# A change to a kernel

A Trainium2 kernel in raw Bass. Each change is traced through the code before it is run; then its result is given, and at the end why.

## The inputs

From the reference program:

~~~python
kernel_name = 'mk_decoder_preln_d1_seqx_r4_1e4f9d'
~~~

The reference program's inputs, by name, type and shape:

~~~text
x: float32 [2, 512, 1024]
ctx_4096: float32 [2, 1024, 1024]
L0_attn_q_codes: int32 [1024, 4096]
L0_attn_q_scales: float32 [8, 4096]
L0_attn_k_codes: int32 [1024, 1024]
L0_attn_k_scales: float32 [8, 1024]
L0_attn_v_codes: int32 [1024, 1024]
L0_attn_v_scales: float32 [8, 1024]
L0_attn_o_codes: int32 [4096, 1024]
L0_attn_o_scales: float32 [32, 1024]
L0_xattn_x1_scale: float32 [1]
L0_xattn_x1_zp: float32 [1]
L0_xattn_x2_scale: float32 [1]
L0_xattn_x2_zp: float32 [1]
L0_ffn_weight: float32 [1024, 1024]
~~~

## The kernel

This version passes the check below. Parts that the changes do not touch are left out, as marked.

~~~python
from contextlib import ExitStack
import numpy as np
import concourse.bass as bass
from concourse import mybir
ALU = mybir.AluOpType
ACT = mybir.ActivationFunctionType
AX_X = mybir.AxisListType.X
F32 = mybir.dt.float32
F16 = mybir.dt.float16
BF16 = mybir.dt.bfloat16
I32 = mybir.dt.int32
P = 128
B, S, D = 2, 512, 1024
NH, NKV, HD, GS = 32, 8, 128, 128
RF = NH // NKV
TT = B * S // P
TB = S // P
KB = D // P
CTX = 1024
NB = D // S
# ... lines 21 to 24 left out
QMAX = 255.0
Q_MID = 128.0
ROUND = 1.5 * 2.0 ** 23
H_UP = 2.0 ** 10
W_UP = 2.0 ** 12
P_UP = 2.0 ** 15
O_UP = 2.0 ** 6
F_UP = 2.0 ** 14
PIECE = 512
CHUNK = 8 * PIECE
KV_CHUNKS = 4
KV_TILES = 8 * KV_CHUNKS
# ... lines 37 to 39 left out
SLOTS = B * RF
N_SLOTS = NKV * SLOTS
O_LAG = TB + 1
# ... lines 43 to 51 left out
def slot_pieces(i, first, last):
    out, at = [], 0
    for s in range(SLOTS):
# ... lines 55 to 57 left out
            if s == i and not (what[0] == "Q" and s < RF and first):
                out.append((at, what))
            at += 1
# ... lines 61 to 66 stand in the diff
SCORE_AT = {3: 0, 2: 512, 0: 896, 1: 1024}
SCORE_COL = {3: 0, 2: 1, 0: 2, 1: 3}
PROB_UNITS = [[(0, 0)], [(1, 0), (3, 384)], [(2, 0)]]
PROB_AT = {0: 0, 1: 512, 3: 896, 2: 1024}
PROB_W = 1280
UNIT_AT = [0, 512, 1024]
UNIT_W = [512, 512, 256]
def build(nc, x_in, ctx_in, codes, scales, q_scalars, ffn_w, rope_cos, rope_sin, ident_in, mask_in, out):
    with ExitStack() as ctx:
        def sb(name, shape, dt):
            return ctx.enter_context(nc.sbuf_tensor(name, shape, dt))
        def psum(name):
            return ctx.enter_context(nc.psum_tensor(name, [P, 2, 512], F32))
        def sem(name):
            return ctx.enter_context(nc.semaphore(name))
        x_acc = sb("x_acc", [P, TT, D], F32)
        hT = sb("hT", [P, 2, KB, TT * P], F16)
        k_sb = sb("k_sb", [P, NKV, 2, B * S], F16)
        v_sb = sb("v_sb", [P, NKV, 2, TT, HD], F16)
        w_a = sb("w_a", [P, 2, CHUNK], F16)
        w_b = sb("w_b", [P, 2, CHUNK], F16)
        ao = sb("ao", [P, B, RF, 2, S], F16)
        prob = sb("prob", [P, PROB_W], F32)
        probT = sb("probT", [P, 2, PROB_W], F16)
        q_sb = sb("q_sb", [P, 2, S], F16)
        rot = sb("rot", [P, S], F32)
        swapped = sb("swapped", [P, S], F32)
        cos_t = sb("cos_t", [P, S], F32)
        sin_t = sb("sin_t", [P, S], F32)
        stage_c = sb("stage_c", [P, 2, PIECE], I32)
        stage_s = sb("stage_s", [P, 2, PIECE], F32)
        ident = sb("ident", [P, P], F32)
        ident_b = sb("ident_b", [P, P], BF16)
        mask_b = sb("mask_b", [P, P], BF16)
        stats = sb("stats", [P, 2, 6], F32)
        mean_var = sb("mean_var", [P, 2], F32)
        root = sb("root", [P, 4], F32)
        neg_max = sb("neg_max", [P, 4], F32)
# ... lines 105 to 124 stand in the diff
        const_cast = sem("const_cast")
        stage_landed = [sem(f"stage_landed{r}") for r in range(2)]
# ... lines 127 to 139 left out
        proj_read = sem("proj_read")
# ... lines 141 to 153 left out
        pv_done = sem("pv_done")
        ao_hi = sem("ao_hi")
        ao_ready = sem("ao_ready")
        o_done = sem("o_done")
# ... lines 158 to 164 stand in the diff
        col_summed = sem("col_summed")
# ... lines 166 to 171 stand in the diff
        wf_split = sem("wf_split")
        x1_normed = sem("x1_normed")
        x1_scaled = sem("x1_scaled")
        x1_shifted = sem("x1_shifted")
        i1_ready = sem("i1_ready")
# ... lines 177 to 180 left out
        x2_ready = sem("x2_ready")
        h3_ready = sem("h3_ready")
# ... lines 183 to 185 left out
        ffn_done = sem("ffn_done")
        y_ready = sem("y_ready")
# ... lines 188 to 190 left out
        ctx_rows = ctx_in.rearrange("b (k p) d -> (b k) p d", p=P)
        wf_rows = ffn_w.rearrange("(k p) d -> k p d", p=P)
        def piece_region(what):
            kind, a, b = what
            return (w_a, (2 * a + b) * PIECE) if kind == "Q" else (w_b, (TB * a + b) * PIECE)
        def body_base(g):
            return g * PER_BODY + BODY_BASE
        def first_and_last(g):
# ... lines 199 to 207 stand in the diff
            def load_piece(n, r):
                sp.dma_start(stage_c[:, r, :], codes[bass.ds(n, 1), :, :].rearrange("a p n -> (a p) n"))\
                    .then_inc(stage_landed[r], 16)
                sp.dma_start(stage_s[:, r, :],
                             scales[bass.ds(n, 1), :].broadcast_to([P, PIECE])).then_inc(stage_landed[r], 16)
            for t in range(TB):
                sp.dma_start(x_acc[:, t, :], x_rows[t]).then_inc(x_landed[t], 16)
            load_piece(0, 0)
            load_piece(1, 1)
            for t in range(TB, TT):
                sp.dma_start(x_acc[:, t, :], x_rows[t]).then_inc(x_landed[t], 16)
            with sp.Fori(1, N_PIECES // 2) as m:
                for r in range(2):
# ... lines 221 to 237 stand in the diff
        def _(pe):
            def three_products(o, stat, mov, first, last):
# ... lines 240 to 242 left out
            def proj_tile(n, r, w_at, stat_is_weight, tok, swait):
                w, col = w_at
                if not (isinstance(n, int) and n < 2):
                    pe.wait_ge(proj_swapped, n - 1)
                    pe.wait_ge(proj_read, n - 1)
# ... lines 248 to 258 left out
            for t in range(TT):
                pe.wait_ge(norm_ready, t + 1)
                for u in range(2):
                    if t >= 1:
                        pe.wait_ge(h_ready, 2 * t - 1 + u)
                    for k in range(4):
                        mm = pe.transpose(probT_ps[:, u, k * P:(k + 1) * P],
# ... lines 266 to 279 left out
            def q_tile(p, i, g):
                h, b = i % RF, i // RF
                if isinstance(g, int) and g == 0:
                    ready = 8 * KV_CHUNKS + 2 * h + 2
                else:
                    base = body_base(g) if h >= 2 else body_base(g - 1)
                    ready = base + (piece_at(("Q", h, 1)) + 1)
                proj_tile(p + KV_TILES, i % 2, (w_a, h * KB * P), True, b * S, (piece_done, ready))
# ... lines 288 to 326 left out
            def o_tile(g, i, k, r):
# ... lines 328 to 336 left out
                for h in range(RF):
                    mm = three_products(out_ps[:, r, :], lambda l: ao[:, b, h, l, tb * P:(tb + 1) * P],
# ... lines 339 to 343 left out
            def wait_out_bank(p, use):
                small = isinstance(p, int)
                if use == 0 and not (small and p < 2):
                    pe.wait_ge(ao_ready, min(p - 1, N_SLOTS) if small else p - 1)
                if use == 1 and not (small and p <= O_LAG):
                    pe.wait_ge(o_added, p * 2 + (-2 * O_LAG))
                if use == 2 and not (small and p < O_LAG):
                    pe.wait_ge(o_added, p * 2 + (1 - 2 * O_LAG))
            def slot(g, i):
                p = g * SLOTS + i
                known = isinstance(p, int)
                prev = (g, i - 1) if i else (g - 1, SLOTS - 1)
                nxt = (g, i + 1) if i < SLOTS - 1 else (g + 1, 0)
                has_prev = not (known and (p == 0 or p > N_SLOTS))
                has_scores = not (known and p >= N_SLOTS)
                has_next = not (known and p >= N_SLOTS - 1)
                has_o = not (known and p < O_LAG)
                if has_prev:
                    turn(p - 1, prev[1], 0)
                    turn(p - 1, prev[1], 1)
                if has_scores:
                    scores(p, i, g, 0)
                    scores(p, i, g, 1)
                if has_prev:
                    turn(p - 1, prev[1], 2)
                if has_o:
                    wait_out_bank(p, 0)
                    o_tile(g, i, 0, out_bank(i, 0))
                if has_scores:
# ... lines 373 to 413 stand in the diff
                i1_ps = probT_ps[:, 0, :].bitcast(BF16)
# ... lines 415 to 420 stand in the diff
                for h in range(NB):
# ... lines 422 to 454 stand in the diff
            act.dma_start(swapped[:, 0:P], mask_in).then_inc(const_landed, 16)
            act.dma_start(cos_t[:, :], rope_cos).then_inc(const_landed, 16)
            act.dma_start(sin_t[:, :], rope_sin).then_inc(const_landed, 16)
            act.dma_start(scal[:, 0:4], q_scalars.broadcast_to([P, 4])).then_inc(scal_landed, 16)
            def root_of(n):
                act.wait_ge(var_ready, n + 1)
                act.activation(root[:, 1:2], root[:, 0:1], ACT.Sqrt).then_inc(root_ready, 1)
            def piece(n, r, region, free=None):
                w, col = region
# ... lines 464 to 468 left out
            def swap(n, r, rope_n):
# ... lines 470 to 473 left out
                act.activation(swapped[64:128, :], proj_ps[0:64, r, :], ACT.Copy).then_inc(proj_swapped, 1)
            def rope_part(n_rope, dst, free=None):
# ... lines 476 to 478 left out
                act.activation(dst, rot[:, :], ACT.Copy).then_inc(rope_hi, 1)
# ... lines 480 to 495 left out
            for n in range(KV_TILES):
# ... lines 497 to 503 left out
                else:
                    act.wait_ge(proj_done, n + 1)
                    act.activation(v_sb[:, (c - 2) * RF:(c - 1) * RF, 0, j, :],
                                   proj_ps[:, n % 2, :].rearrange("p (h d) -> p h d", h=RF), ACT.Copy,
                                   scale=1.0 / (H_UP * W_UP)).then_inc(proj_swapped, 1)
# ... lines 509 to 512 left out
            def probT_part(p, i, u):
                r = (3 * i + u) % 2
                act.wait_ge(t_done, p * 3 + (u + 1))
                if u == 0 and not (isinstance(p, int) and p == 0):
                    act.wait_ge(pv_done, p)
                act.activation(probT[:, 0, UNIT_AT[u]:UNIT_AT[u] + UNIT_W[u]], probT_ps[:, r, 0:UNIT_W[u]],
                               ACT.Copy, scale=P_UP).then_inc(probT_hi, 1)
            def exps(p, i, u):
# ... lines 521 to 524 left out
                for qb, off in SCORE_UNITS[u]:
                    w, c = (qb + 1) * P, SCORE_COL[qb]
                    ins = act.activation(prob[:, SCORE_AT[qb]:SCORE_AT[qb] + w], score_ps[:, r, off:off + w], ACT.Exp,
# ... lines 528 to 534 stand in the diff
                first, last = first_and_last(g)
# ... lines 536 to 541 stand in the diff
                if has_scores:
                    for u in range(3):
                        exps(p, i, u)
                    for at, what in slot_pieces(i, first, last):
                        if what[0] == "O":
                            if first:
                                free = (proj_done, KV_TILES)
                            elif what[1] == 0:
                                free = (o_done, g * 16 + (-4))
                            else:
                                free = (o_done, g * 16)
                        else:
# ... lines 554 to 559 stand in the diff
                if has_prev:
                    pb = pi // RF
                    act.wait_ge(pv_done, p)
                    if not (known and p - 1 < SLOTS):
                        act.wait_ge(o_done, g * 16 + (8 * pb - 8) if i else g * 16 - 12)
                    act.activation(ao[:, pb, pi % RF, 0, :], out_ps[:, (3 * i + 1) % 2, :], ACT.Copy,
# ... lines 566 to 597 stand in the diff
                n_root[0] += 1
            def x1_part(t):
                next_root()
                act.wait_ge(x1_normed, t + 1)
                act.activation(xn[:, t % 2, :], xn[:, t % 2, :], ACT.Identity, scale=scal[:, 4:5],
                               bias=scal[:, 1:2]).then_inc(x1_scaled, 1)
                act.wait_ge(x1_shifted, t + 1)
# ... lines 605 to 612 stand in the diff
            def h3_part(t):
                for u in range(2):
                    act.wait_ge(h3_turned, 2 * t + u + 1)
# ... lines 616 to 631 stand in the diff
                pool.wait_ge(proj_swapped, n + 1)
                pool.tensor_tensor(swapped[:, :], swapped[:, :], sin_t[:, :], ALU.mult).then_inc(sin_done, 1)
            pool.wait_ge(const_landed, 16 * 4)
# ... lines 635 to 641 stand in the diff
                    for qb, col in SCORE_COL.items():
                        at, w = SCORE_AT[qb], (qb + 1) * P
                        ins = pool.tensor_tensor(prob[:, at:at + w], prob[:, at:at + w],
                                                 row_inv[:, col:col + 1].broadcast_to([P, w]), ALU.mult)
                    ins.then_inc(norm_done, 1)
# ... lines 647 to 652 stand in the diff
            def then_own(ins):
                chain[0] += 1
                ins.then_inc(own, 1)
                dve.wait_ge(own, chain[0])
# ... lines 657 to 662 stand in the diff
                then_own(ins)
                then_own(dve.bn_aggr(mean_var[:, :], stats[:, :, :]))
                dve.tensor_scalar(root[:, 0:1], mean_var[:, 1:2], EPS, None, ALU.add).then_inc(var_ready, 1)
                dve.wait_ge(root_ready, n + 1)
                then_own(dve.reciprocal(root[:, 2:3], root[:, 1:2]))
                then_own(dve.scalar_tensor_tensor(root[:, 3:4], root[:, 2:3], root[:, 0:1], root[:, 2:3],
                                                  ALU.mult, ALU.mult))
                then_own(dve.tensor_scalar(root[:, 3:4], root[:, 3:4], -0.5, 1.5, ALU.mult, ALU.add))
                then_own(dve.tensor_tensor(root[:, 3:4], root[:, 3:4], root[:, 2:3], ALU.mult))
            def normalise(dst, src):
                return dve.tensor_scalar(dst, src, mean_var[:, 0:1], root[:, 3:4], ALU.subtract, ALU.mult)
            def piece_scale(n, r):
                dve.wait_ge(stage_landed[r], (n - r) * 16 + 32)
                dve.scalar_tensor_tensor(stage_s[:, r, :], stage_c[:, r, :], -CODE_ZERO, stage_s[:, r, :],
                                         ALU.add, ALU.mult).then_inc(piece_scaled, 1)
            def piece_lo(n, r, region):
                w, col = region
                dve.wait_ge(piece_hi, n + 1)
                dve.scalar_tensor_tensor(w[:, 1, col:col + PIECE], stage_s[:, r, :], W_UP, w[:, 0, col:col + PIECE],
                                         ALU.mult, ALU.subtract).then_inc(piece_done, 1)
            for t in range(TT):
# ... lines 684 to 687 left out
                normalise(hn[:, t % 2, :], x_acc[:, t, :]).then_inc(norm_ready, 1)
# ... lines 689 to 721 left out
            def probT_lo(p, i, u):
                at, w = UNIT_AT[u], UNIT_W[u]
                dve.wait_ge(probT_hi, p * 3 + (u + 1))
                dve.scalar_tensor_tensor(probT[:, 1, at:at + w], probT_ps[:, (3 * i + u) % 2, 0:w], P_UP,
                                         probT[:, 0, at:at + w], ALU.mult, ALU.subtract).then_inc(probT_ready, 1)
            def maxima(p, i, units):
                cols = []
                for u in units:
                    dve.wait_ge(s_done, p * 3 + (u + 1))
                    for qb, off in SCORE_UNITS[u]:
                        c = SCORE_COL[qb]
                        cols.append(c)
                        ins = dve.tensor_reduce(neg_max[:, c:c + 1], score_ps[:, (3 * i + u) % 2, off:off + (qb + 1) * P],
                                                AX_X, ALU.max)
                ins.then_inc(max_raw, 1)
                dve.wait_ge(max_raw, p * 2 + (1 if 0 in units else 2))
                lo, hi = min(cols), max(cols) + 1
                dve.tensor_scalar(neg_max[:, lo:hi], neg_max[:, lo:hi], -SOFT_SCALE, None, ALU.mult)\
                    .then_inc(max_ready, 1)
            def o_add(p, i, k):
                t = (2 * (i - O_LAG) + k) % 16
                tb, nh = TB * (t // 8) + t % 4, (t // 4) % 2
                dve.wait_ge(o_done, p * 2 + (k + 1 - 2 * O_LAG))
# ... lines 745 to 751 stand in the diff
                first, last = first_and_last(g)
                has_prev = not (known and (p == 0 or p > N_SLOTS))
                has_scores = not (known and p >= N_SLOTS)
                has_next = not (known and p >= N_SLOTS - 1)
                has_o = not (known and p < O_LAG)
                if has_prev:
                    probT_lo(p - 1, pi, 0)
                    probT_lo(p - 1, pi, 1)
                if has_scores:
                    maxima(p, i, (0, 1))
                if has_prev:
                    probT_lo(p - 1, pi, 2)
                if has_o:
                    o_add(p, i, 0)
                if has_scores:
                    maxima(p, i, (2,))
                    todo = [(body_base(g) + at, at % 2, piece_region(what)) for at, what in slot_pieces(i, first, last)]
                    for n, r, region in todo[:2]:
                        piece_scale(n, r)
                    dve.wait_ge(exp_done, p * 3 + 3)
                    dve.reciprocal(row_inv[:, :], row_sum[:, :]).then_inc(inv_ready, 1)
                    for k, (n, r, region) in enumerate(todo):
# ... lines 774 to 779 stand in the diff
                    dve.wait_ge(ao_hi, p)
                    dve.scalar_tensor_tensor(ao[:, pi // RF, pi % RF, 1, :], out_ps[:, (3 * i + 1) % 2, :],
                                             O_UP / P_UP, ao[:, pi // RF, pi % RF, 0, :],
                                             ALU.mult, ALU.subtract).then_inc(ao_ready, 1)
# ... lines 784 to 841 stand in the diff
                                  ALU.min, ALU.subtract).then_inc(x1_shifted, 1)
# ... lines 843 to 862 stand in the diff
                    dve.scalar_tensor_tensor(h3_T[:, t % 2, 1, 4 * u:4 * u + 4, :],
# ... lines 864 to 888 stand in the diff
def _stream(q, k, v, o, rows):
    q, k = _pairs_apart(q), _pairs_apart(k)
    def heads(w, h, half):
        t = w[:, h * HD:(h + 1) * HD].reshape(KB, rows, HD)[half * 4:half * 4 + 4]
        return t.transpose(1, 0, 2).reshape(rows, PIECE)
# ... lines 894 to 923 left out
    rows, cols = np.arange(P)[:, None], np.arange(P)[None, :]
# ... lines 925 to 945 left out
~~~

## The check

Each version is built for the chip and then run in the instruction-level simulator with its race detector on. The run must end, and the outputs must be finite and agree with the reference within bounds. A version can fail by a data race, a semaphore race, a deadlock, NaN or inf, wrong values, a read of memory that it has not written, or a refusal by the build. The simulator fills memory that was never written with NaN and refuses most reads of bytes that still belong to an earlier tile. The race detector takes semaphore waits and drains, with what follows from them, as order. Queue order serves between TensorE's matmuls and transposes, except in the row-tile case below; on another engine it does not order a compute instruction's write after an earlier compute instruction's read, whatever the distance. It also counts as data races, when nothing orders them, two engines on one PSUM bank and 32-partition quadrant, reads included; two matmuls from different row tiles of one tiling mode into one bank and quadrant; and two Pool instructions in which different Q7 cores both read or both write the same 16 partitions, the cores being counted from each operand's start partition. A wait on an engine's compute instruction covers its earlier compute instructions. Most reads of SBUF or PSUM bytes last written under another tensor's name are refused, padding included.

## Change 1, to the kernel above

~~~diff
--- before.py
+++ after.py
@@ -61,6 +61,7 @@
     return out
 def piece_at(what, last=False):
     return next(at for s in range(SLOTS) for at, w in slot_pieces(s, False, last) if w == what)
+CTX_GROUPS = B * KB // 4
 PER_BODY = 16
 BODY_BASE = FIRST_PIECES - 4
 SCORE_UNITS = [[(3, 0)], [(2, 0), (0, 384)], [(1, 0)]]
@@ -105,20 +106,32 @@
         row_sum = sb("row_sum", [P, 4], F32)
         row_inv = sb("row_inv", [P, 4], F32)
         scal = sb("scal", [P, 10], F32)
-        hn = ao[:, :, :, :, :].rearrange("p b h l t -> p (b h l t)").bitcast(F32).rearrange("p (r n) -> p r n", r=4)
-        bw_T = k_sb
-        i2 = v_sb[:, :, :, :, :].rearrange("p h l t d -> p (h l t d)").bitcast(BF16).rearrange(
-            "p (b k n) -> p b k n", b=B, k=KB)
-        raw = hT[:, :, :, :].rearrange("p l k t -> p (l k t)").bitcast(F32).rearrange("p (r n) -> p r n", r=8)
-        wa32 = w_a[:, :, :].rearrange("p l n -> p (l n)").bitcast(F32).rearrange("p (r n) -> p r n", r=4)
-        wb32 = w_b[:, :, :].rearrange("p l n -> p (l n)").bitcast(F32).rearrange("p (r n) -> p r n", r=4)
-        xn = wa32[:, 0:2, :]
-        h3 = wa32[:, 2:4, :]
-        cc = wb32[:, 0:2, :]
-        i1 = wb32[:, 2, :].bitcast(BF16).rearrange("p (r n) -> p r n", r=2)
-        i1_T = wb32[:, 3, :].bitcast(BF16).rearrange("p (r k t) -> p r k t", r=2, k=KB)
-        h3_T = hn[:, 0:2, :].bitcast(F16).rearrange("p r (l k t) -> p r l k t", l=2, k=KB)
-        ones_b = stage_s[:, 0, 0:P // 2].bitcast(BF16)
+        ones_b = sb("ones_b", [P, P], BF16)
+        ctx_raw = sb("ctx_raw", [P, S], F32)
+        sums = sb("sums", [P, 8], F32)
+        def words(t, pattern, rows):
+            return t.rearrange(pattern).bitcast(F32).rearrange("p (r n) -> p r n", r=rows)
+        hn = words(ao[:, :, :, :, :], "p b h l t -> p (b h l t)", 4)
+        i2_place = [k_sb[:, :, :, :].bitcast(BF16),
+                    v_sb[:, :, :, :, :].rearrange("p h l t d -> p h l (t d)").bitcast(BF16)]
+        hT32 = words(hT[:, :, :, :], "p l k t -> p (l k t)", 8)
+        wf_raw, wf_sign, wf_out, xn = hT32[:, 0:2, :], hT32[:, 2, :], hT32[:, 3:5, :], hT32[:, 5:7, :]
+        i1 = hT32[:, 7, :].bitcast(BF16).rearrange("p (r n) -> p r n", r=2)
+        wa32 = words(w_a[:, :, :], "p l n -> p (l n)", 4)
+        cc = wa32[:, 2:4, :]
+        i1_T = probT[:, :, :].rearrange("p l n -> p (l n)")[:, 0:2 * D].bitcast(BF16).rearrange(
+            "p (r k t) -> p r k t", r=2, k=KB)
+        h3 = [stage_c[:, :, :].bitcast(F32).rearrange("p r n -> p (r n)"),
+              stage_s[:, :, :].rearrange("p r n -> p (r n)")]
+        h3_T = w_b[:, :, :].rearrange("p l n -> p (l n)").rearrange("p (r l k t) -> p r l k t", r=4, l=2, k=KB)
+        def bw_T(k, l):
+            if k < 4:
+                return k_sb[:, 4 + k, l, :] if k < 3 else v_sb[:, 4, l, :, :].rearrange("p t d -> p (t d)")
+            if k < 6:
+                return v_sb[:, 1 + k, l, :, :].rearrange("p t d -> p (t d)")
+            return wa32[:, k - 6, :].bitcast(F16)[:, l * D:(l + 1) * D]
+        def i2_tile(m):
+            return i2_place[(m // 2) % 2][:, m // 4, m % 2, :]
         proj_ps, score_ps, probT_ps, out_ps = psum("proj_ps"), psum("score_ps"), psum("probT_ps"), psum("out_ps")
         x_landed = [sem(f"x_landed{t}") for t in range(TT)]
         const_landed = sem("const_landed")
@@ -158,7 +171,7 @@
         o_added = sem("o_added")
         scal_landed = sem("scal_landed")
         scal_ready = sem("scal_ready")
-        raw_landed = [sem(f"raw_landed{r}") for r in range(4)]
+        ctx_landed = sem("ctx_landed")
         ctx_scaled = sem("ctx_scaled")
         ctx_shifted = sem("ctx_shifted")
         ctx_ready = sem("ctx_ready")
@@ -166,6 +179,7 @@
         cc_ready = sem("cc_ready")
         wf_landed = [sem(f"wf_landed{r}") for r in range(2)]
         wf_abs = sem("wf_abs")
+        wf_diff = sem("wf_diff")
         wf_ready = sem("wf_ready")
         wf_turned = sem("wf_turned")
         wf_hi = sem("wf_hi")
@@ -199,9 +213,15 @@
             return isinstance(g, int) and g == 0, isinstance(g, int) and g == NKV - 1
         def each_group(eng, body):
             body(0)
-            with eng.Fori(1, NKV - 1) as g:
+            with eng.Fori(1, CTX_GROUPS + 1) as g:
+                body(g, True)
+            with eng.Fori(CTX_GROUPS + 1, NKV - 1) as g:
                 body(g)
             body(NKV - 1)
+        def ctx_half(g, i):
+            q = (g - 1) * SLOTS + i
+            dst = i2_place[i // 4][:, bass.ds(g - 1, 1), (i // 2) % 2, (i % 2) * S:(i % 2 + 1) * S]
+            return q, dst.rearrange("p a n -> p (a n)")
         block = ctx.enter_context(nc.Block())
         @block.sync
         def _(sp):
@@ -221,17 +241,12 @@
                     sp.wait_ge(piece_done, m * 2 + (r - 1))
                     load_piece(m * 2 + r, r)
             sp.wait_ge(proj_done, KV_TILES + N_SLOTS)
-            sp.wait_ge(pv_done, N_SLOTS)
-            for t in range(B * KB):
-                if t >= 4:
-                    sp.wait_ge(ctx_ready, t - 3)
-                sp.dma_start(raw[:, t % 4, :], ctx_rows[t]).then_inc(raw_landed[t % 4], 16)
-                if t < KB:
-                    if t >= 2:
-                        sp.wait_ge(wf_ready, t - 1)
-                    sp.dma_start(raw[:, 4 + t % 2, :], wf_rows[t]).then_inc(wf_landed[t % 2], 16)
+            for t in range(KB):
+                if t >= 2:
+                    sp.wait_ge(wf_ready, t - 1)
+                sp.dma_start(wf_raw[:, t % 2, :], wf_rows[t]).then_inc(wf_landed[t % 2], 16)
             for t in range(TT):
-                sp.wait_ge(y_ready, t + 1)
+                sp.wait_ge(y_ready, 2 * t + 2)
                 sp.dma_start(out_rows[t], x_acc[:, t, :]).then_inc(out_stored, 16)
             sp.wait_ge(out_stored, 16 * TT)
         @block.tensor
@@ -373,41 +388,39 @@
                     scores(p, i, g, 2)
                 if has_next:
                     q_tile(p + 1, nxt[1], nxt[0])
+                elif has_scores:
+                    column_sums()
                 if has_prev:
                     wait_out_bank(p, 1)
                     weigh(p - 1, prev[1], prev[0], out_bank(i, 1))
                 if has_o:
                     wait_out_bank(p, 2)
                     o_tile(g, i, 1, out_bank(i, 2))
-            q_tile(0, 0, 0)
-            def body(g):
-                for i in range(SLOTS):
-                    slot(g, i)
-            each_group(pe, body)
-            for i in range(O_LAG):
-                slot(NKV, i)
-            for t in range(KB):
+            def column_sums():
+                pe.wait_ge(scal_ready, 1)
+                pe.wait_ge(ctx_ready, 2 * B * KB)
+                pe.wait_ge(proj_read, KV_TILES + N_SLOTS)
+                for b in range(B):
+                    for h in range(NB):
+                        if b:
+                            pe.wait_ge(cc_ready, h + 1)
+                        for k in range(KB):
+                            mm = pe.matmul(proj_ps[:, h, :], ones_b[:, :], i2_tile(b * KB + k)[:, h * S:(h + 1) * S],
+                                           start=(k == 0), stop=(k == KB - 1))
+                        mm.then_inc(col_summed, 1)
+            def turn_weights(t):
                 pe.wait_ge(wf_ready, t + 1)
+                banks = (score_ps, proj_ps)[t % 2]
+                if t == 1:
+                    pe.wait_ge(cc_ready, B * NB)
+                if t >= 2:
+                    pe.wait_ge(wf_split, 2 * t - 2)
                 for u in range(2):
-                    if t >= 1:
-                        pe.wait_ge(wf_split, 2 * t - 1 + u)
                     for k in range(4):
-                        mm = pe.transpose(score_ps[:, u, k * P:(k + 1) * P],
-                                          raw[:, 6 + t % 2, (4 * u + k) * P:(4 * u + k + 1) * P], ident[:, :])
+                        mm = pe.transpose(banks[:, u, k * P:(k + 1) * P],
+                                          wf_out[:, t % 2, (4 * u + k) * P:(4 * u + k + 1) * P], ident[:, :])
                     mm.then_inc(wf_turned, 1)
-            pe.wait_ge(scal_ready, 1)
-            for b in range(B):
-                for h in range(NB):
-                    pe.wait_ge(ctx_ready, (b + 1) * KB)
-                    pe.wait_ge(o_added, 2 * N_SLOTS)
-                    if b:
-                        pe.wait_ge(cc_ready, h + 1)
-                    for k in range(KB):
-                        mm = pe.matmul(out_ps[:, h, :], ones_b, i2[:, b, k, h * S:(h + 1) * S],
-                                       start=(k == 0), stop=(k == KB - 1))
-                    mm.then_inc(col_summed, 1)
-            def cross(t):
-                b = t // TB
+            def turn_i1(t):
                 pe.wait_ge(i1_ready, t + 1)
                 if t >= 1:
                     pe.wait_ge(i1T_ready, t)
@@ -415,6 +428,8 @@
                 for k in range(KB):
                     mm = pe.transpose(i1_ps[:, k * P:(k + 1) * P], i1[:, t % 2, k * P:(k + 1) * P], ident_b[:, :])
                 mm.then_inc(i1_turned, 1)
+            def cross(t):
+                b = t // TB
                 pe.wait_ge(i1T_ready, t + 1)
                 if t == 0:
                     pe.wait_ge(wf_split, 2 * KB)
@@ -422,33 +437,50 @@
                     if t >= 1:
                         pe.wait_ge(x2_ready, 2 * t - 1 + h)
                     for k in range(KB):
-                        mm = pe.matmul(score_ps[:, h, :], i1_T[:, t % 2, k, :], i2[:, b, k, h * S:(h + 1) * S],
+                        mm = pe.matmul(score_ps[:, h, :], i1_T[:, t % 2, k, :],
+                                       i2_tile(b * KB + k)[:, h * S:(h + 1) * S],
                                        start=(k == 0), stop=(k == KB - 1))
                     mm.then_inc(xat_done, 1)
-            def dense(t):
+            def turn_h3(t):
                 pe.wait_ge(h3_ready, t + 1)
                 for u in range(2):
                     if t == 0:
-                        pe.wait_ge(cc_ready, B * NB)
+                        pe.wait_ge(o_added, 2 * N_SLOTS)
                     else:
                         pe.wait_ge(h3_split, 2 * t - 1 + u)
                     for k in range(4):
                         mm = pe.transpose(out_ps[:, u, k * P:(k + 1) * P],
-                                          h3[:, t % 2, (4 * u + k) * P:(4 * u + k + 1) * P], ident[:, :])
+                                          h3[t % 2][:, (4 * u + k) * P:(4 * u + k + 1) * P], ident[:, :])
                     mm.then_inc(h3_turned, 1)
+            def dense(t):
                 pe.wait_ge(h3_split, 2 * t + 2)
                 for h in range(NB):
                     if t >= 1:
-                        pe.wait_ge(y_ready, t)
+                        pe.wait_ge(y_ready, 2 * t - 1 + h)
                     for k in range(KB):
                         mm = three_products(proj_ps[:, h, :], lambda l: h3_T[:, t % 2, l, k, :],
-                                            lambda l: bw_T[:, k, l, h * S:(h + 1) * S], k == 0, k == KB - 1)
+                                            lambda l: bw_T(k, l)[:, h * S:(h + 1) * S], k == 0, k == KB - 1)
                     mm.then_inc(ffn_done, 1)
-            for t in range(TT + 1):
-                if t < TT:
-                    cross(t)
-                if t >= 1:
-                    dense(t - 1)
+            q_tile(0, 0, 0)
+            def body(g, with_ctx=False):
+                for i in range(SLOTS):
+                    slot(g, i)
+            each_group(pe, body)
+            for i in range(O_LAG):
+                if i < KB // 2:
+                    turn_weights(2 * i)
+                    turn_weights(2 * i + 1)
+                else:
+                    turn_i1(0)
+                    cross(0)
+                slot(NKV, i)
+            for t in range(TT):
+                if t + 1 < TT:
+                    turn_i1(t + 1)
+                turn_h3(t)
+                if t + 1 < TT:
+                    cross(t + 1)
+                dense(t)
         @block.scalar
         def _(act):
             act.dma_start(ident[:, :], ident_in).then_inc(const_landed, 16)
@@ -528,7 +560,7 @@
                                          bias=neg_max[:, c:c + 1], scale=SOFT_SCALE,
                                          accum_out=row_sum[:, c:c + 1])
                 ins.then_inc(exp_done, 1)
-            def slot(g, i):
+            def slot(g, i, with_ctx=False):
                 p = g * SLOTS + i
                 known = isinstance(p, int)
                 pi = (i - 1) % SLOTS
@@ -536,6 +568,11 @@
                 has_prev = not (known and (p == 0 or p > N_SLOTS))
                 has_scores = not (known and p >= N_SLOTS)
                 has_next = not (known and p >= N_SLOTS - 1)
+                if with_ctx:
+                    q, _ = ctx_half(g, i)
+                    act.wait_ge(ctx_ready, q)
+                    tile = ctx_rows[bass.ds((g - 1) * 4 + i // 2, 1), :, (i % 2) * S:(i % 2 + 1) * S]
+                    act.dma_start(ctx_raw[:, :], tile.rearrange("a p n -> (a p) n")).then_inc(ctx_landed, 16)
                 if has_prev:
                     for u in range(3):
                         probT_part(p - 1, pi, u)
@@ -554,6 +591,10 @@
                             gg = g if i >= RF else g - 1
                             free = (proj_done, gg * SLOTS + (KV_TILES + RF + what[1] + 1))
                         piece(body_base(g) + at, at % 2, piece_region(what), free)
+                if with_ctx:
+                    act.wait_ge(ctx_landed, q * 16 + 16)
+                    act.activation(ctx_raw[:, :], ctx_raw[:, :], ACT.Identity, scale=scal[:, 5:6],
+                                   bias=scal[:, 3:4]).then_inc(ctx_scaled, 1)
                 if has_next:
                     q_swap(p + 1, (i + 1) % SLOTS)
                     q_hi(p + 1, False)
@@ -566,32 +607,22 @@
                                    scale=O_UP / P_UP).then_inc(ao_hi, 1)
             q_swap(0, 0)
             q_hi(0, True)
-            def body(g):
+            def body(g, with_ctx=False):
                 for i in range(SLOTS):
-                    slot(g, i)
-            each_group(act, body)
-            slot(NKV, 0)
-            act.wait_ge(scal_ready, 1)
-            for t in range(B * KB):
-                act.wait_ge(raw_landed[t % 4], 16 * (t // 4 + 1))
-                act.activation(raw[:, t % 4, :], raw[:, t % 4, :], ACT.Identity, scale=scal[:, 5:6],
-                               bias=scal[:, 3:4]).then_inc(ctx_scaled, 1)
-                if t == 0:
-                    act.wait_ge(o_done, 2 * N_SLOTS)
-                if t < KB:
-                    act.wait_ge(wf_landed[t % 2], 16 * (t // 2 + 1))
-                    if t >= 2:
-                        act.wait_ge(wf_ready, t - 1)
-                    act.activation(hn[:, 2, :], raw[:, 4 + t % 2, :], ACT.Abs,
-                                   accum_out=row_sum[:, t % 2:t % 2 + 1])
-                    if t >= 1:
-                        act.wait_ge(wf_ready, t)
-                    act.activation(hn[:, 3, :], raw[:, 4 + t % 2, :], ACT.Sign).then_inc(wf_abs, 1)
-                    for u in range(2):
-                        act.wait_ge(wf_turned, 2 * t + u + 1)
-                        act.activation(bw_T[:, 4 * u:4 * u + 4, 0, t * P:(t + 1) * P],
-                                       score_ps[:, u, :].rearrange("p (k t) -> p k t", k=4), ACT.Copy, scale=F_UP)\
-                            .then_inc(wf_hi, 1)
+                    slot(g, i, with_ctx)
+            def weight_sums(t):
+                act.wait_ge(wf_landed[t % 2], 16 * (t // 2 + 1))
+                if t >= 1:
+                    act.wait_ge(wf_diff, t)
+                act.activation(wf_sign, wf_raw[:, t % 2, :], ACT.Abs, accum_out=sums[:, t % 2:t % 2 + 1])
+                act.activation(wf_sign, wf_raw[:, t % 2, :], ACT.Sign).then_inc(wf_abs, 1)
+            def weight_hi(t):
+                for u in range(2):
+                    act.wait_ge(wf_turned, 2 * t + u + 1)
+                    for k in range(4):
+                        ins = act.activation(bw_T(4 * u + k, 0)[:, t * P:(t + 1) * P],
+                                             (score_ps, proj_ps)[t % 2][:, u, k * P:(k + 1) * P], ACT.Copy, scale=F_UP)
+                    ins.then_inc(wf_hi, 1)
             n_root = [TT]
             def next_root():
                 root_of(n_root[0])
@@ -605,8 +636,8 @@
                 if t >= 2:
                     act.wait_ge(i1_turned, t - 1)
                 act.activation(i1[:, t % 2, :], xn[:, t % 2, :], ACT.Identity, scale=1.0,
-                               accum_out=row_inv[:, t % 2:t % 2 + 1]).then_inc(i1_ready, 1)
-            def turn_part(t):
+                               accum_out=sums[:, 4 + t % 2:5 + t % 2]).then_inc(i1_ready, 1)
+            def i1_T_part(t):
                 act.wait_ge(i1_turned, t + 1)
                 act.activation(i1_T[:, t % 2, :, :].rearrange("p k t -> p (k t)"),
                                probT_ps[:, 0, :].bitcast(BF16), ACT.Copy).then_inc(i1T_ready, 1)
@@ -616,16 +647,30 @@
                     act.activation(h3_T[:, t % 2, 0, 4 * u:4 * u + 4, :],
                                    out_ps[:, u, :].rearrange("p (k t) -> p k t", k=4), ACT.Copy, scale=H_UP)\
                         .then_inc(h3_hi, 1)
-            x1_part(0)
-            for t in range(TT + 1):
-                if t < TT:
-                    turn_part(t)
-                    if t + 1 < TT:
-                        x1_part(t + 1)
-                if t >= 1:
-                    h3_part(t - 1)
-                if t < TT:
-                    next_root()
+            each_group(act, body)
+            weight_sums(0)
+            weight_sums(1)
+            for i in range(O_LAG):
+                if i < KB // 2:
+                    weight_hi(2 * i)
+                    weight_hi(2 * i + 1)
+                    if 2 * i + 2 < KB:
+                        weight_sums(2 * i + 2)
+                        weight_sums(2 * i + 3)
+                    else:
+                        x1_part(0)
+                else:
+                    i1_T_part(0)
+                    x1_part(1)
+                if i == 0:
+                    slot(NKV, 0)
+            for t in range(TT):
+                next_root()
+                if t + 2 < TT:
+                    x1_part(t + 2)
+                if t + 1 < TT:
+                    i1_T_part(t + 1)
+                h3_part(t)
         @block.gpsimd
         def _(pool):
             def sine(n_rope, n):
@@ -635,7 +680,7 @@
             for n in range(16):
                 sine(n, n)
             sine(16, KV_TILES)
-            def body(g):
+            def body(g, with_ctx=False):
                 for i in range(SLOTS):
                     p = g * SLOTS + i
                     pool.wait_ge(inv_ready, p + 1)
@@ -647,6 +692,10 @@
                     if not (isinstance(p, int) and p >= N_SLOTS - 1):
                         sine(p + 17, p + (KV_TILES + 1))
             each_group(pool, body)
+            for t in range(KB):
+                pool.wait_ge(wf_diff, t + 1)
+                pool.tensor_tensor(wf_out[:, t % 2, :], wf_out[:, t % 2, :], wf_raw[:, t % 2, :], ALU.add)\
+                    .then_inc(wf_ready, 1)
         @block.vector
         def _(dve):
             chain = [0]
@@ -657,6 +706,14 @@
             dve.wait_ge(const_landed, 16 * 4)
             nc.vector.tensor_copy(ident_b[:, :], ident[:, :])
             nc.vector.tensor_copy(mask_b[:, :], swapped[:, 0:P]).then_inc(const_cast, 1)
+            dve.wait_ge(scal_landed, 16)
+            dve.reciprocal(scal[:, 4:5], scal[:, 0:1])
+            dve.reciprocal(scal[:, 5:6], scal[:, 2:3])
+            dve.tensor_scalar(scal[:, 6:7], scal[:, 1:2], -1.0, Q_MID, ALU.mult, ALU.add)
+            dve.tensor_scalar(scal[:, 7:8], scal[:, 3:4], -1.0, Q_MID, ALU.mult, ALU.add)
+            dve.tensor_scalar(scal[:, 8:9], scal[:, 3:4], -float(CTX), Q_MID * CTX, ALU.mult, ALU.add)
+            dve.tensor_tensor(scal[:, 9:10], scal[:, 0:1], scal[:, 2:3], ALU.mult)
+            dve.memset(ones_b[:, :], 1.0).then_inc(scal_ready, 1)
             def row_stats(src, n):
                 for h in range(NB):
                     ins = dve.bn_stats(stats[:, h, :], src[:, h * S:(h + 1) * S])
@@ -745,7 +802,7 @@
                 xs = x_acc[:, tb, nh * S:(nh + 1) * S]
                 dve.scalar_tensor_tensor(xs, out_ps[:, (3 * i + 2 * k) % 2, :], 1.0 / (O_UP * W_UP), xs,
                                          ALU.mult, ALU.add).then_inc(o_added, 1)
-            def slot(g, i):
+            def slot(g, i, with_ctx=False):
                 p = g * SLOTS + i
                 known = isinstance(p, int)
                 pi = (i - 1) % SLOTS
@@ -774,6 +831,14 @@
                         if k >= 2:
                             piece_scale(n, r)
                         piece_lo(n, r, region)
+                if with_ctx:
+                    q, dst = ctx_half(g, i)
+                    dve.wait_ge(ctx_scaled, q + 1)
+                    dve.tensor_scalar(ctx_raw[:, :], ctx_raw[:, :], 0.0, ROUND, ALU.max, ALU.add)\
+                        .then_inc(ctx_shifted, 1)
+                    dve.wait_ge(ctx_shifted, q + 1)
+                    dve.tensor_scalar(dst, ctx_raw[:, :], ROUND + QMAX, ROUND + Q_MID, ALU.min, ALU.subtract)\
+                        .then_inc(ctx_ready, 1)
                 if has_next:
                     q_rope(p + 1, (i + 1) % SLOTS)
                 if has_prev:
@@ -784,58 +849,39 @@
                 if has_o:
                     o_add(p, i, 1)
             q_rope(0, 0)
-            def body(g):
+            def body(g, with_ctx=False):
                 for i in range(SLOTS):
-                    slot(g, i)
-            each_group(dve, body)
-            for i in range(O_LAG):
-                slot(NKV, i)
-            dve.wait_ge(scal_landed, 16)
-            dve.reciprocal(scal[:, 4:5], scal[:, 0:1])
-            dve.reciprocal(scal[:, 5:6], scal[:, 2:3])
-            dve.tensor_scalar(scal[:, 6:7], scal[:, 1:2], -1.0, Q_MID, ALU.mult, ALU.add)
-            dve.tensor_scalar(scal[:, 7:8], scal[:, 3:4], -1.0, Q_MID, ALU.mult, ALU.add)
-            dve.tensor_scalar(scal[:, 8:9], scal[:, 3:4], -float(CTX), Q_MID * CTX, ALU.mult, ALU.add)
-            then_own(dve.tensor_tensor(scal[:, 9:10], scal[:, 0:1], scal[:, 2:3], ALU.mult))
-            dve.memset(ones_b, 1.0).then_inc(scal_ready, 1)
-            def ctx_shift(t):
-                dve.wait_ge(ctx_scaled, t + 1)
-                dve.tensor_scalar(raw[:, t % 4, :], raw[:, t % 4, :], 0.0, ROUND, ALU.max, ALU.add)\
-                    .then_inc(ctx_shifted, 1)
-            def ctx_cut(t):
-                dve.wait_ge(ctx_shifted, t + 1)
-                dve.tensor_scalar(i2[:, t // KB, t % KB, :], raw[:, t % 4, :], ROUND + QMAX, ROUND + Q_MID,
-                                  ALU.min, ALU.subtract).then_inc(ctx_ready, 1)
-            for t in range(B * KB):
-                ctx_shift(t)
-                ctx_cut(t)
-                if t < KB:
-                    dve.wait_ge(wf_abs, t + 1)
-                    col = t % 2
-                    then_own(dve.tensor_scalar(root[:, 0:1], row_sum[:, col:col + 1], 1.0 / D, None, ALU.mult))
-                    if t >= 2:
-                        dve.wait_ge(wf_turned, 2 * t - 2)
-                    wt = raw[:, 6 + t % 2, :]
-                    then_own(dve.tensor_scalar(raw[:, 4 + col, :], raw[:, 4 + col, :], 1.0, -1.0, ALU.min, ALU.max))
-                    then_own(dve.scalar_tensor_tensor(wt, hn[:, 3, :], root[:, 0:1], raw[:, 4 + col, :],
-                                                      ALU.mult, ALU.subtract))
-                    dve.tensor_tensor(wt, wt, raw[:, 4 + col, :], ALU.add).then_inc(wf_ready, 1)
-                    for u in range(2):
-                        dve.wait_ge(wf_hi, 2 * t + u + 1)
-                        dve.scalar_tensor_tensor(bw_T[:, 4 * u:4 * u + 4, 1, t * P:(t + 1) * P],
-                                                 score_ps[:, u, :].rearrange("p (k t) -> p k t", k=4), F_UP,
-                                                 bw_T[:, 4 * u:4 * u + 4, 0, t * P:(t + 1) * P],
-                                                 ALU.mult, ALU.subtract).then_inc(wf_split, 1)
-            for b in range(B):
-                for h in range(NB):
-                    dve.wait_ge(col_summed, b * NB + h + 1)
-                    dve.tensor_scalar(cc[:, b, h * S:(h + 1) * S], out_ps[:, h, :], scal[:, 8:9], scal[:, 6:7],
-                                      ALU.add, ALU.mult).then_inc(cc_ready, 1)
+                    slot(g, i, with_ctx)
+            def weight_diff(t):
+                dve.wait_ge(wf_abs, t + 1)
+                col, w = t % 2, wf_raw[:, t % 2, :]
+                dve.tensor_scalar(sums[:, 2 + col:3 + col], sums[:, col:col + 1], 1.0 / D, None, ALU.mult)
+                then_own(dve.tensor_scalar(w, w, 1.0, -1.0, ALU.min, ALU.max))
+                if t >= 2:
+                    dve.wait_ge(wf_turned, 2 * t - 2)
+                dve.scalar_tensor_tensor(wf_out[:, col, :], wf_sign, sums[:, 2 + col:3 + col], w,
+                                         ALU.mult, ALU.subtract).then_inc(wf_diff, 1)
+            def weight_lo(t):
+                for u in range(2):
+                    dve.wait_ge(wf_hi, 2 * t + u + 1)
+                    for k in range(4):
+                        ins = dve.scalar_tensor_tensor(bw_T(4 * u + k, 1)[:, t * P:(t + 1) * P],
+                                                       (score_ps, proj_ps)[t % 2][:, u, k * P:(k + 1) * P], F_UP,
+                                                       bw_T(4 * u + k, 0)[:, t * P:(t + 1) * P],
+                                                       ALU.mult, ALU.subtract)
+                    ins.then_inc(wf_split, 1)
+            def column_part():
+                for b in range(B):
+                    for h in range(NB):
+                        dve.wait_ge(col_summed, b * NB + h + 1)
+                        dve.tensor_scalar(cc[:, b, h * S:(h + 1) * S], proj_ps[:, h, :], scal[:, 8:9], scal[:, 6:7],
+                                          ALU.add, ALU.mult).then_inc(cc_ready, 1)
             n_root = [TT]
-            def x1_part(t):
+            def x1_norm(t):
                 row_stats(x_acc[:, t, :], n_root[0])
                 n_root[0] += 1
                 normalise(xn[:, t % 2, :], x_acc[:, t, :]).then_inc(x1_normed, 1)
+            def x1_quant(t):
                 dve.wait_ge(x1_scaled, t + 1)
                 then_own(dve.tensor_scalar(xn[:, t % 2, :], xn[:, t % 2, :], 0.0, ROUND, ALU.max, ALU.add))
                 dve.tensor_scalar(xn[:, t % 2, :], xn[:, t % 2, :], ROUND + QMAX, ROUND + Q_MID,
@@ -843,20 +889,21 @@
             def x2_part(t):
                 b = t // TB
                 dve.wait_ge(i1_ready, t + 1)
-                then_own(dve.tensor_tensor(row_sum[:, 2:3], row_inv[:, t % 2:t % 2 + 1], scal[:, 7:8], ALU.mult))
+                then_own(dve.tensor_tensor(sums[:, 6:7], sums[:, 4 + t % 2:5 + t % 2], scal[:, 7:8], ALU.mult))
                 for h in range(NB):
                     dve.wait_ge(xat_done, 2 * t + h + 1)
-                    y = rot[:, :]
+                    y = (rot, swapped)[h][:, :]
+                    dve.scalar_tensor_tensor(y, score_ps[:, h, :], sums[:, 6:7], cc[:, b, h * S:(h + 1) * S],
+                                             ALU.add, ALU.add).then_inc(x2_ready, 1)
+                dve.wait_ge(x2_ready, 2 * t + 2)
+                for h in range(NB):
                     xs = x_acc[:, t, h * S:(h + 1) * S]
-                    ins = dve.scalar_tensor_tensor(y, score_ps[:, h, :], row_sum[:, 2:3], cc[:, b, h * S:(h + 1) * S],
-                                                   ALU.add, ALU.add)
-                    ins.then_inc(x2_ready, 1)
-                    dve.wait_ge(x2_ready, 2 * t + h + 1)
-                    then_own(dve.scalar_tensor_tensor(xs, y, scal[:, 9:10], xs, ALU.mult, ALU.add))
+                    ins = dve.scalar_tensor_tensor(xs, (rot, swapped)[h][:, :], scal[:, 9:10], xs, ALU.mult, ALU.add)
+                then_own(ins)
             def h3_part(t):
                 row_stats(x_acc[:, t, :], n_root[0])
                 n_root[0] += 1
-                normalise(h3[:, t % 2, :], x_acc[:, t, :]).then_inc(h3_ready, 1)
+                normalise(h3[t % 2], x_acc[:, t, :]).then_inc(h3_ready, 1)
             def h3_lo(t):
                 for u in range(2):
                     dve.wait_ge(h3_hi, 2 * t + u + 1)
@@ -864,25 +911,45 @@
                                              out_ps[:, u, :].rearrange("p (k t) -> p k t", k=4), H_UP,
                                              h3_T[:, t % 2, 0, 4 * u:4 * u + 4, :],
                                              ALU.mult, ALU.subtract).then_inc(h3_split, 1)
-            def y_part(t):
-                for h in range(NB):
-                    dve.wait_ge(ffn_done, 2 * t + h + 1)
-                    xs = x_acc[:, t, h * S:(h + 1) * S]
-                    ins = dve.scalar_tensor_tensor(xs, proj_ps[:, h, :], 1.0 / (H_UP * F_UP), xs, ALU.mult, ALU.add)
-                ins.then_inc(y_ready, 1)
-            x1_part(0)
-            for t in range(TT + 1):
-                if t + 1 < TT:
-                    x1_part(t + 1)
-                if t >= 1:
-                    h3_lo(t - 1)
-                if t < TT:
+            def y_part(t, h):
+                dve.wait_ge(ffn_done, 2 * t + h + 1)
+                xs = x_acc[:, t, h * S:(h + 1) * S]
+                dve.scalar_tensor_tensor(xs, proj_ps[:, h, :], 1.0 / (H_UP * F_UP), xs, ALU.mult, ALU.add)\
+                    .then_inc(y_ready, 1)
+            each_group(dve, body)
+            column_part()
+            weight_diff(0)
+            weight_diff(1)
+            for i in range(O_LAG):
+                if i < KB // 2:
+                    weight_lo(2 * i)
+                    weight_lo(2 * i + 1)
+                    if 2 * i + 2 < KB:
+                        weight_diff(2 * i + 2)
+                        weight_diff(2 * i + 3)
+                    else:
+                        x1_norm(0)
+                        x1_quant(0)
+                else:
+                    x1_norm(1)
+                    x1_quant(1)
+                    x2_part(0)
+                slot(NKV, i)
+            for t in range(TT):
+                if t:
                     x2_part(t)
-                    h3_part(t)
-                if t >= 1:
-                    y_part(t - 1)
-def _weight_stream(a, rows):
-    return np.concatenate(rows, axis=0)
+                h3_part(t)
+                if t + 2 < TT:
+                    x1_norm(t + 2)
+                if t:
+                    y_part(t - 1, 0)
+                if t + 2 < TT:
+                    x1_quant(t + 2)
+                if t:
+                    y_part(t - 1, 1)
+                h3_lo(t)
+            y_part(TT - 1, 0)
+            y_part(TT - 1, 1)
 def _pairs_apart(w):
     r, n = w.shape
     return w.reshape(r, n // HD, HD // 2, 2).transpose(0, 1, 3, 2).reshape(r, n)
~~~

### Trace

1. Hunks in order:
   - CTX_GROUPS = B*KB//4 = 4.
   - New tensors ones_b, ctx_raw, sums. Views are moved: wf_* / xn / i1 into hT, cc and bw_T(6..7) into w_a, i1_T into probT, h3 into stage_c/stage_s, h3_T into w_b, i2 into k_sb/v_sb heads 0..3.
   - raw_landed is replaced by ctx_landed, and wf_diff is new.
   - each_group has two Fori ranges, and ctx_half is new.
   - SP: context loads leave, the pv_done wait leaves, y_ready counts 2 per tile.
   - PE: column_sums sits inside the slot; turn_weights, turn_i1, turn_h3 are split out; the tail is interleaved with slot(NKV, i).
   - ACT: context DMA and affine in the slots, then weight_sums/weight_hi/x1 in the tail.
   - Pool: the wf_out add.
   - DVE: scal work early, context rounding in the slots, column_part, weight_diff/weight_lo, split x1, x2 and y parts.

2. Space. Large tensors: x_acc, hT, k_sb, v_sb 131072; w_a, w_b 32768; ao 16384; prob and probT 10240; q_sb 2048; rot, swapped, cos_t, sin_t 8192; stages 8192; ident, ident_b, mask_b 1024. That is 209920. Small ones are 160 bytes unpadded, and the new ones 256 + 2048 + 32. The total is 212416 bytes, against about 208 KiB = 212992. Padding the small tensors to 32 bytes adds under 200. It fits on the printed names. PSUM is unchanged at four 4 KiB tensors.

3. Loop ranges: body(0), g = 1..4 with context, g = 5..6 without, body(7). All groups run once. Context halves q = (g-1)*8 + i give 0..31, so ctx_ready ends at 32 = 2*B*KB.

4. Placement. First trip g=1, i=0: tile 0, k_sb head 0, l 0, columns 0..511. Middle g=2, i=5: tile 4+2 = 6, v_sb head 1, l 0, second half. i2_tile(6): place (3)%2 = 1, head 1, l 0. Last g=4, i=7: tile 15, v_sb head 3, l 1; i2_tile(15) gives place 1, head 3, l 1. The mappings agree.

5. Are heads g-1 free when overwritten? K: in slot (g,0) DVE has passed `dve.wait_ge(s_done, p * 3 + (u + 1))` for slot p, which covers PE's scores of p-1, the last user of head g-1. V is first written at i=4; DVE had passed `dve.wait_ge(ao_hi, p)` in slot (g,0), and ACT gave it after `act.wait_ge(pv_done, p)`. Both closed.

6. ctx_raw chain: the ACT DMA waits `ctx_ready, q`, then the affine waits `ctx_landed, q * 16 + 16` with a single DMA in flight, then DVE waits `ctx_scaled, q + 1`, and its second instruction waits `ctx_shifted, q + 1`. For q=0 the values are 0, 16, 1, 1; for q=31 they are 31, 512, 32, 32. Each access is ordered. scal[:, 5:6] is written before any later DVE increment that ACT has awaited by group 1. The DVE scal instructions do not read each other's results.

7. PE at the last slot. Slot (7,7) has p = 63. has_scores: 63 >= 64 is false, so true. has_next: 63 >= 63, so false. Thus `elif has_scores: column_sums()` runs there. It waits scal_ready 1, ctx_ready 32 and proj_read 96. The proj_ps reader on ACT, q_swap(63), precedes ACT's q_hi(63), on which scores(63) should depend; that wait is in left-out lines.

8. Inside column_sums: b=0 issues h=0 and h=1, col_summed reaches 2. For b=1, h=0 the line is `pe.wait_ge(cc_ready, h + 1)`, that is cc_ready >= 1. Who raises it? Only `column_part` on DVE, called after `each_group(dve, body)`. So DVE must first finish slot (7,7).

9. What does DVE need in slot 63? has_prev is true, so it meets `dve.wait_ge(ao_hi, p)` with p = 63. ACT raises ao_hi once per slot from p=1, so the 63rd increment belongs to ACT's slot 63, behind `act.wait_ge(pv_done, p)` = 63. pv_done advances once per weigh, by the count of that same wait: slot 1 needs 1 from weigh(0). The 63rd comes from weigh(62).

10. Where does PE issue weigh(62)? In slot 63, in the block `if has_prev: wait_out_bank(p, 1); weigh(p - 1, ...)`, which stands after the column_sums branch. PE is stopped at cc_ready >= 1 before it. The cycle is PE column_sums b=1 -> DVE column_part -> DVE slot 63 ao_hi 63 -> ACT pv_done 63 -> PE weigh(62). No other engine increments cc_ready.

11. Could an earlier pv_done surplus break the cycle? If pv_done were raised more than once per weigh, `pv_done, p` would not protect out_ps in the passing kernel. Even so, DVE's slot 63 ends with `o_add(p, i, 1)`, waiting o_done >= 2*63 + 2 - 10 = 118. That is the second o_tile of slot 63, issued by `o_tile(g, i, 1, out_bank(i, 2))` after column_sums. The o_done count runs 2 per slot from p=5: (63-5+1)*2 = 118, exactly that tile. So a second, independent edge closes the cycle.

12. Remaining places. Two ACT instructions in weight_sums both write wf_sign (Abs, then Sign) with no wait between them. That could be taken as an unordered write pair. ACT reaches weight_sums only after slot 63, where it is itself held at pv_done 63, so the question is never met. The wf_raw DMAs wait proj_done 96, which frees hT. i1_T, h3_T and bw_T(6..7) are written after PE work that follows their old readers. x2_part orders rot and swapped through `x2_ready, 2 * t + 2`. The y_ready count of 2t + 2 matches one increment per half.

13. Weighing. Up to slot 62 the additions are ordered and the operands legal. At slot 63 the second batch of column sums needs evacuation by a DVE that is waiting for PE work queued behind those sums. This holds on every schedule and comes before the only suspicious write pair. The forecast is a hang.

Verdict before the run: it deadlocks (chance of passing: 3 in 100).

### Result

The version deadlocked.

~~~text
DeadlockException: Deadlock detected!
simulate(): machine quiescent with 57 timeline(s) still parked — deadlock:
  core 0 I-103: parked on SemWait { wait: SyncWait { sync_type: semaphore, id: 156, ant_name: Some("wf_ready"), wait_mode: sem_ge_imm, wait_value: Some(1), wait_reg: None }, receive_overhead_ns: 0 }
  core 0 I-10643: parked on SemWait { wait: SyncWait { sync_type: semaphore, id: 140, ant_name: Some("ao_hi"), wait_mode: sem_ge_imm, wait_value: Some(63), wait_reg: None }, receive_overhead_ns: 7 }
[cut]
~~~

## Trying a fix

Step 10 found the cycle; the printed `ao_hi` 63 wait of I-10643 is its DVE link, `wf_ready` 1 a consequence, and the rest is cut. Batch b=1 must follow slot 63. Separately, step 12's double write of `wf_sign` is given distinct targets.

~~~diff
--- before.py
+++ after.py
@@ -390,5 +390,5 @@
                     q_tile(p + 1, nxt[1], nxt[0])
                 elif has_scores:
-                    column_sums()
+                    column_sums([0])
                 if has_prev:
                     wait_out_bank(p, 1)
@@ -397,9 +397,9 @@
                     wait_out_bank(p, 2)
                     o_tile(g, i, 1, out_bank(i, 2))
-            def column_sums():
+            def column_sums(batches):
                 pe.wait_ge(scal_ready, 1)
                 pe.wait_ge(ctx_ready, 2 * B * KB)
                 pe.wait_ge(proj_read, KV_TILES + N_SLOTS)
-                for b in range(B):
+                for b in batches:
                     for h in range(NB):
                         if b:
@@ -467,4 +467,5 @@
                     slot(g, i)
             each_group(pe, body)
+            column_sums(range(1, B))
             for i in range(O_LAG):
                 if i < KB // 2:
@@ -615,5 +616,5 @@
                 if t >= 1:
                     act.wait_ge(wf_diff, t)
-                act.activation(wf_sign, wf_raw[:, t % 2, :], ACT.Abs, accum_out=sums[:, t % 2:t % 2 + 1])
+                act.activation(xn[:, 0, :], wf_raw[:, t % 2, :], ACT.Abs, accum_out=sums[:, t % 2:t % 2 + 1])
                 act.activation(wf_sign, wf_raw[:, t % 2, :], ACT.Sign).then_inc(wf_abs, 1)
             def weight_hi(t):
~~~

PE now passes `weigh(62)` and both output tiles of slot 63 before it waits on `cc_ready`, so DVE can reach `column_part`. The `col_summed` count stays 4. The Abs by-product uses free `xn` bytes; `wf_diff` orders its repeats, and DVE awaits `wf_abs` 8 before `x1_norm(0)`. The main risk is the tail, which the hang hid: its waits close on the printed lines, but left-out lines could still hide a race. Chance of passing: 80 in 100.

The patched version passed the check.

The run confirms that with batch 1 after slot 63 the version ends and its outputs agree; the patched version was not run on a chip. The patch cures the cycle. It gives up the place of batch 1 inside slot 63; batch 0 stays there. The word "must" in the try is too strong: moving `column_part` into the Vector engine's slot 63, before `dve.wait_ge(ao_hi, p)`, would break the same cycle with batch 1 left in place. The Abs target was not tested alone, so its need is unproven.

## Why change 1 failed

The rule comes from the code: each engine's stream blocks in order at a semaphore wait, so nothing queued behind a wait may be needed to satisfy it. Before the change the column sums and their evacuation ran after all the slots on both engines. The Trainium skill's page on debugging hangs lists an unsatisfiable set of semaphore waits as a cause of a hang, so a chip would hang too (not run).

The trace in hindsight. Steps 8 to 10 decided it. Step 11's 2*63 + 2 - 10 = 118 and 59*2 = 118 recount correctly. Step 7's ordering of the `proj_ps` reader and step 9's `pv_done` count, one per weigh, rest on left-out lines; the message fits the latter.

Step 12 left open two ScalarE writes to `wf_sign`, Abs and then Sign, with no wait between. The deadlock comes first, and the patched version does not have the pair: its Abs writes `xn[:, 0, :]`. So no run settles whether the check would object.

To carry over. When a semaphore wait, such as one for the reuse of a bank, is moved earlier in an engine's stream, check that the increments it counts can come without any work queued behind that wait, directly or through other engines.
